# A change to a kernel

A Trainium2 kernel in raw Bass. Each change is traced through the code before it is run; then its result is given, and at the end why.

## The kernel

This version passes the check below. Parts that the changes do not touch are left out, as marked.

~~~python
from contextlib import ExitStack
import concourse.bass as bass
from concourse import mybir
import numpy as np
P = 128
ALU = mybir.AluOpType
ACT = mybir.ActivationFunctionType
AX = mybir.AxisListType
F32 = mybir.dt.float32
BF16 = mybir.dt.bfloat16
I32 = mybir.dt.int32
EPS = 1e-5
FAR = 1.0e30
SKIP = float(1 << 20)
CUTOFF = 5.0
# ... lines 16 to 23 stand in the diff
    SPECIES = table.shape[0]
    DC = D // P
    HD = 32
    HPC = P // HD
# ... lines 28 to 33 stand in the diff
    REST_P = REST // REST_J
    assert REST_P * REST_J == REST and REST_P % 16 == 0 and REST_P <= P and G % 2 == 0
    EB = 2 * P
    B = -(-E // EB)
    T = 2 * B
    FULL_T, REST_E = divmod(E, P)
    assert T == FULL_T + 1 and B % 2 == 1 and T <= P
    ctx = ExitStack()
    def sb(name, shape, dt=F32):
        return ctx.enter_context(nc.sbuf_tensor(name, shape, dt))
    def sem(name):
        return ctx.enter_context(nc.semaphore(name))
    def sems(name):
        return [sem(f"{name}{i}") for i in range(2)]
    ps = ctx.enter_context(nc.psum_tensor("ps", [P, 8, 512], F32))
    def bank(k):
        return ps[:, k, :].rearrange("p (c n) -> p c n", c=2)
    ident = sb("ident", [P, P])
    ones_mean = sb("ones_mean", [P, P])
# ... lines 53 to 58 stand in the diff
    wc_mean = sb("wc_mean", [P, 2 * DC])
    w_mix = sb("w_mix", [P, DC, D])
# ... lines 61 to 67 left out
    wd = sb("wd", [RBF + 1, D])
# ... lines 69 to 71 left out
    rows_i = sb("rows_i", [T, 3, P], I32)
    rows_f = sb("rows_f", [T, 4, P])
    cols = sb("cols", [P, 4, T])
# ... lines 75 to 100 stand in the diff
    same = sb("same", [P, 2, EB])
    neg = sb("neg", [P, 2, EB])
# ... lines 103 to 108 left out
    atT = sb("atT", [RBF + 1, EB])
    emb = sb("emb", [P, 2, EB])
# ... lines 111 to 117 stand in the diff
    ev = sb("ev", [P, 2, EB])
    den = sb("den", [P, 2, 2, EB])
    num = sb("num", [P, 2, 2, EB])
    agg = sb("agg", [P, 2, 2, EB])
    rd = sb("rd", [P, 2, 2, HPC])
    rdx = sb("rdx", [P, 2, 2, P])
# ... lines 124 to 137 stand in the diff
    s_pad = sem("pads_set")
    s_const = sem("constants_set")
# ... lines 140 to 150 left out
    s_echain = sem("edge_arithmetic")
    s_idx = sem("edge_indices_ready")
    s_hs = sem("constants_cleared")
    s_wsum = sem("weight_sums")
# ... lines 155 to 175 stand in the diff
    s_w1 = sem("node_weights_landed")
# ... lines 177 to 183 stand in the diff
    e_hot = sem("onehot_ready")
    e_same = sem("same_receiver_ready")
    e_neg = sem("restart_offset_ready")
# ... lines 187 to 197 left out
    e_atp = sem("attributes_transposed")
# ... lines 199 to 201 left out
    e_wdp = sem("filter_product")
    e_msg = sem("messages_ready")
# ... lines 204 to 210 stand in the diff
    e_ev = sem("weighted_values_ready")
    e_den = sem("denominator_ready")
    e_num = sem("numerator_ready")
    e_agg = sem("aggregate_ready")
    e_denp = sem("denominator_columns")
    e_rd = sem("reciprocal_ready")
# ... lines 217 to 220 left out
    e_z = sem("edge_z_ready")
    e_zp = sem("edge_z_transposed")
# ... lines 223 to 236 stand in the diff
    o_steps = out[0:(G - 1) * STEP, :].rearrange("(g p j) d -> g p (j d)", p=P, j=ROWS)
    x_rest = x[(G - 1) * STEP:N, :].rearrange("(p j) d -> p (j d)", j=REST_J)
    o_rest = out[(G - 1) * STEP:N, :].rearrange("(p j) d -> p (j d)", j=REST_J)
    attr_blocks = attr[0:(B - 1) * EB, :].rearrange("(b t p) r -> b p t r", t=2, p=P)
    ntype_rows = ntype.rearrange("(n a) -> n a", a=1)
    def cut_to(g_last, np_, nj):
        return (REST_P, REST_J) if g_last else (np_, nj)
    def own(eng, passed):
        eng.sem_inc(passed, 1)
    @block.sync
    def _(sp):
        with nc.allow_non_contiguous_dma(reason="bias columns, once"):
# ... lines 249 to 256 stand in the diff
                n = a.shape[0]
                full = n // P
                sp.dma_start(rows_i[0:full, k, :], a[0:full * P].rearrange("(t p) -> t p", p=P)).then_inc(s_rows, 16)
                sp.dma_start(rows_i[full:full + 1, k, 0:n - full * P],
                             a[full * P:n].rearrange("(t p) -> t p", t=1)).then_inc(s_rows, 16)
            sp.dma_start(rows_f[0:FULL_T, 3, :], weight[0:FULL_T * P].rearrange("(t p) -> t p", p=P)).then_inc(s_rows, 16)
            sp.dma_start(rows_f[FULL_T:FULL_T + 1, 3, 0:REST_E],
                         weight[FULL_T * P:E].rearrange("(t p) -> t p", t=1)).then_inc(s_rows, 16)
            sp.dma_start(w_raw[:, 0:3 * DC, :], w_qkv.rearrange("(c p) n -> p c n", p=P)).then_inc(s_w, 16)
            sp.dma_start(w_raw[:, 3 * DC:, :], w_ff.rearrange("(c p) n -> p c n", p=P)).then_inc(s_w, 16)
            sp.dma_start(bff_col[:], b_ff.rearrange("(c p) -> p c", p=P)).then_inc(s_w, 16)
            sp.dma_start(bqkv[:], b_qkv.rearrange("(c p) -> p c", p=P)).then_inc(s_w, 16)
# ... lines 269 to 295 stand in the diff
        load_attr(0, 0)
        load_attr(0, 1)
        with sp.Fori(1, (B - 1) // 2) as h:
            for par in range(2):
                load_attr(h, par)
        sp.wait_ge(e_atc, 3 * (B - 2))
        e0 = (B - 1) * EB
        sp.dma_start(at[:, 0, 0, :], attr[e0:e0 + P, :]).then_inc(e_at[0], 16)
        sp.dma_start(at[0:REST_E, 0, 1, :], attr[e0 + P:E, :]).then_inc(e_at[0], 16)
        for par in range(2):
            sp.wait_ge(n_out[par], 16 * (G // 2))
    @block.gpsimd
    def _(pool):
# ... lines 309 to 311 left out
        pool.memset(ident[:], 0.0).then_inc(s_pad, 1)
        pool.memset(neg_half[:], -0.5).then_inc(s_const, 1)
        pool.memset(ones_mean[:], 1.0 / D).then_inc(s_const, 1)
        pool.wait_ge(s_pad, 1)
# ... lines 316 to 374 stand in the diff
        def gathers(h, par):
            b = 2 * h + par
# ... lines 377 to 436 stand in the diff
            pool.tensor_copy(idx_b[:, 2, 2 * par:2 * par + 2], idx[:, b, 4:6]).then_inc(e_sci, 1)
        def scatter(h, par):
            b = 2 * h + par
            pool.wait_ge(e_sci, b + 1)
            pool.wait_ge(e_oe, 2 * (b + 1))
            own(pool, s_pool_passed)
            for t in range(2):
                pool.indirect_dma_start(out, bass.IndirectOffsetOnAxis(idx_b[:, 2, 2 * par + t:2 * par + t + 1], 0), oe[:, par, t, :], None,
# ... lines 445 to 472 stand in the diff
            pool.wait_ge(n_out[par], 16 * (G // 2))
        edge(0, 0, one=False, two=False)
        edge(0, 1, two=False)
        for par in range(2):
            edge(1, par)
        with pool.Fori(2, (B - 1) // 2) as h:
            for par in range(2):
                edge(h, par)
        L = (B - 1) // 2
        edge(L, 0, ahead=False)
        edge(L, 1, now=False, ahead=False)
        edge(L + 1, 0, now=False, ahead=False, one=False)
        pool.wait_ge(e_sc[0], 16 * 2 * (L + 1))
        pool.wait_ge(e_sc[1], 16 * 2 * L)
    @block.tensor
    def _(pe):
        mm = pe.matmul
# ... lines 490 to 503 left out
        def z_transposes(h, par, np_=P, nj=ROWS):
# ... lines 505 to 512 left out
        def z_product(h, par, np_=P, nj=ROWS):
# ... lines 514 to 528 left out
        def node(h, par, last=False):
            hn, pn = back(h, par, -1)
            if last:
                z_transposes(hn, pn, REST_P, REST_J)
            else:
                z_transposes(hn, pn)
            z_product(h, par)
        node(0, 1)
        for par in range(2):
# ... lines 538 to 543 left out
        def project(out_bank, weights, moving, done):
            for c in range(2):
                for k in range(DC):
                    last = mm(bank(out_bank)[:, c, :], wT[:, k, weights + c * P:weights + (c + 1) * P], moving[:, k, :],
                              start=k == 0, stop=k == DC - 1)
            last.then_inc(done, 1)
        def edge(h, par, now=True, one=True):
            b = 2 * h + par
            h1, p1 = back(h, par, 1)
# ... lines 553 to 566 stand in the diff
                        last = pe.transpose(bank(1)[:, c, t * P:(t + 1) * P], xs[:, par, t, c * P:(c + 1) * P], ident[:])
                last.then_inc(e_xsp, 1)
                after(pe, e_emb, b)
                for c in range(DC):
                    for t in range(2):
                        last = pe.transpose(bank(2)[:, c, t * P:(t + 1) * P], xd[:, par, t, c * P:(c + 1) * P], ident[:])
                last.then_inc(e_xdp, 1)
            if one:
                pe.wait_ge(e_den, 2 * (b1 + 1))
# ... lines 576 to 583 stand in the diff
                after(pe, e_t2, b - 1)
                project(3, 0, xdT[:, par], e_qp)
# ... lines 586 to 588 left out
            if one:
                pe.wait_ge(e_rdx, b1 + 1)
                pe.wait_ge(e_d, b1 + 1)
# ... lines 592 to 596 left out
            if now:
                after(pe, e_y, 2 * (b - 1))
                project(5, 2 * D, xsT, e_vp)
                pe.wait_ge(e_atc, 3 * (b + 1))
# ... lines 601 to 649 left out
        edge(0, 0, one=False)
        edge(0, 1)
        for par in range(2):
# ... lines 653 to 656 left out
        L = (B - 1) // 2
        edge(L, 0)
        edge(L, 1, now=False)
    @block.scalar
    def _(act):
        for k in range(DC):
            for r in range(2):
                act.wait_ge(s_wtp, 8 * k + 4 * r + 4)
                act.activation(wT[:, k, r * 512:(r + 1) * 512], ps[:, 4 + 2 * k + r, :], ACT.Copy).then_inc(s_wtc, 1)
        act.wait_ge(s_echain, 7)
        act.activation(ct[:, 3, :], ct[:, 2, :], ACT.Sin, bias=half_pi[:], scale=-float(np.pi) / CUTOFF).then_inc(s_sin, 1)
        def zT_copy(h, par):
            g = 2 * h + par
            for c in range(DC):
# ... lines 671 to 690 stand in the diff
            node(1, par)
# ... lines 692 to 700 stand in the diff
            h2, p2 = back(h, par, 2)
            b2 = 2 * h2 + p2
            if now:
                after(act, e_same, b - 1)
                after(act, e_dbc, 2 * b)
# ... lines 706 to 711 stand in the diff
                act.wait_ge(e_xdp, b + 1)
                after(act, e_z, 2 * (b - 1))
                act.activation(xdT[:, par].rearrange("p c n -> p (c n)"), ps[:, 2, :], ACT.Copy).then_inc(e_xdc, 1)
            if one:
                act.wait_ge(e_rd, b1 + 1)
                after(act, e_rdp, b1)
                act.activation(rdx[:].rearrange("p t c (h a) -> p (t c h) a", a=HD),
                               rd[:].rearrange("p t c (h a) -> p (t c h) a", a=1).to_broadcast([P, 4 * HPC, HD]), ACT.Copy).then_inc(e_rdx, 1)
            if now:
                act.wait_ge(e_qp, b + 1)
                after(act, e_prod, 2 * b)
                for c in range(2):
                    act.activation(qT[:, c, :], bank(3)[:, c, :], ACT.Identity, bias=bqkv[:, c:c + 1]).then_inc(e_q, 1)
                act.wait_ge(e_vp, b + 1)
                after(act, e_ev, b)
                for c in range(2):
# ... lines 728 to 738 stand in the diff
                act.activation(atT[:], ps[0:RBF + 1, 0, 0:EB], ACT.Copy).then_inc(e_atT, 1)
# ... lines 740 to 757 stand in the diff
            edge(1, par)
        with act.Fori(2, (B - 1) // 2) as h:
# ... lines 760 to 766 stand in the diff
    def _(dve):
        dve.memset(head_sum[:], 0.0).then_inc(s_hs, 1)
        dve.memset(half_pi[:], float(np.pi) / 2).then_inc(s_hs, 1)
# ... lines 770 to 776 stand in the diff
        dve.wait_ge(s_id, 1)
        for c in range(DC):
            dve.tensor_tensor(wc[:, c, c * P:(c + 1) * P], wc[:, c, c * P:(c + 1) * P], ident[:], ALU.add).then_inc(s_wchain, 1)
        dve.wait_ge(s_wchain, 2)
        dve.tensor_reduce(wc_mean[:], wc[:], AX.X, ALU.add).then_inc(s_wsum, 1)
        dve.tensor_reduce(bc_mean[:], bc[:], AX.X, ALU.add).then_inc(s_wsum, 1)
        dve.wait_ge(s_wsum, 2)
        dve.tensor_scalar(wc_mean[:], wc_mean[:], 1.0 / D, None, ALU.mult).then_inc(s_wsum, 1)
        dve.tensor_scalar(bc_mean[:], bc_mean[:], 1.0 / D, None, ALU.mult).then_inc(s_wsum, 1)
        dve.wait_ge(s_wsum, 4)
        for c in range(2 * DC):
            dve.tensor_scalar(wc[:, c, :], wc[:, c, :], wc_mean[:, c:c + 1], None, ALU.subtract).then_inc(s_wchain, 1)
        dve.tensor_scalar(bc[:], bc[:], bc_mean[:], None, ALU.subtract).then_inc(s_wchain, 1)
        dve.wait_ge(s_cm, 1)
        for c in range(DC):
            dve.tensor_tensor(w_mix[:, c, :], wc[:, c, :], ps[:, 0, 0:D], ALU.subtract).then_inc(s_wready, 1)
# ... lines 793 to 799 left out
        dve.tensor_scalar(ct_i[:], ct[:, 0, :], 0.5 / CUTOFF, None, ALU.mult).then_inc(s_echain, 1)
        dve.wait_ge(s_echain, 2)
        dve.tensor_copy(ct[:, 1, :], ct_i[:]).then_inc(s_echain, 1)
        dve.wait_ge(s_echain, 3)
        dve.scalar_tensor_tensor(out=ct[:, 2, :], in0=ct[:, 1, :], scalar=-2.0 * CUTOFF, in1=ct[:, 0, :], op0=ALU.mult, op1=ALU.add).then_inc(s_echain, 1)
        dve.wait_ge(s_echain, 4)
        dve.scalar_tensor_tensor(out=ct[:, 0, :], in0=ct[:, 2, :], scalar=-1.0, in1=ct[:, 2, :], op0=ALU.mult, op1=ALU.max).then_inc(s_echain, 1)
        dve.wait_ge(s_echain, 5)
        dve.tensor_scalar(ct[:, 1, :], ct[:, 0, :], -1.0, 2.0 * CUTOFF, ALU.mult, ALU.add).then_inc(s_echain, 1)
        dve.wait_ge(s_echain, 6)
        dve.tensor_tensor(ct[:, 2, :], ct[:, 0, :], ct[:, 1, :], ALU.min).then_inc(s_echain, 1)
        dve.wait_ge(s_sin, 1)
        dve.tensor_scalar(ct[:, 0, :], ct[:, 3, :], 0.5, 0.5, ALU.mult, ALU.add).then_inc(s_echain, 1)
        dve.tensor_tensor(ct[:, 1, :], cols[:, 1, :], cols[:, 2, :], ALU.is_equal).then_inc(s_echain, 1)
        dve.wait_ge(s_echain, 9)
        def pairs(a):
            return a.rearrange("p (b t) -> p b t", t=2)
# ... lines 817 to 825 stand in the diff
        dve.tensor_tensor(tab_res[:], tab[:], tab3[:, 0, :], ALU.subtract).then_inc(s_tab, 1)
        dve.wait_ge(s_tab, 2)
        dve.tensor_copy(tab3[:, 1, :], tab_res[:]).then_inc(s_tab, 1)
        dve.wait_ge(s_tab, 3)
        dve.tensor_tensor(tab[:], tab_res[:], tab3[:, 1, :], ALU.subtract).then_inc(s_tab, 1)
# ... lines 831 to 834 left out
        dve.tensor_copy(lane[:], lane_i[:]).then_inc(s_idx, 1)
        def stats(h, par, np_=P, nj=ROWS):
            g = 2 * h + par
            dve.wait_ge(n_z, g + 1)
            after(dve, n_mv, g - 1)
            for j in range(nj):
# ... lines 841 to 856 stand in the diff
                last = dve.scalar_tensor_tensor(out=yn[0:np_, par, j * D:(j + 1) * D],
                                                in0=ps[0:np_, 4 + 2 * par + j // 2, (j % 2) * D:(j % 2 + 1) * D],
                                                scalar=r1[0:np_, par, j:j + 1], in1=bc[0:np_, :], op0=ALU.mult, op1=ALU.add)
            last.then_inc(n_yy, 1)
        def final(h, par, np_=P, nj=ROWS):
            g = 2 * h + par
# ... lines 863 to 883 stand in the diff
        with dve.Fori(2, G // 2 - 1) as h:
# ... lines 885 to 892 stand in the diff
            h1, p1 = back(h, par, 1)
            b1 = 2 * h1 + p1
            if now:
                dve.wait_ge(e_bcp, b + 1)
                dve.wait_ge(e_dbc, 2 * (b + 1))
                after(dve, e_embp, b)
# ... lines 899 to 910 stand in the diff
                for c in range(2):
                    dve.wait_ge(e_q, 2 * b + c + 1)
                    dve.scalar_tensor_tensor(out=prod[:, c, :], in0=bank(4)[:, c, :], scalar=bqkv[:, 2 + c:3 + c], in1=qT[:, c, :],
                                             op0=ALU.add, op1=ALU.mult).then_inc(e_prod, 1)
            if one:
                dve.wait_ge(e_rdp, b1 + 1)
                dve.wait_ge(e_num, 2 * (b1 + 1))
                after(dve, e_ffp, b1)
                dve.tensor_tensor(oT[:], bank(6), num[:, p1], ALU.mult).then_inc(e_o, 1)
                dve.wait_ge(e_ffp, b1 + 1)
                after(dve, e_mixp, b1)
                for c in range(2):
                    dve.scalar_tensor_tensor(out=zeT[:, c, :], in0=bank(1)[:, c, :], scalar=bff_col[:, c:c + 1], in1=xdT[:, p1, c, :],
                                             op0=ALU.add, op1=ALU.add).then_inc(e_z, 1)
            if now:
# ... lines 926 to 931 left out
                for c in range(2):
                    dve.tensor_tensor_scan(out=mx[:, par, c, 1:EB + 1], data0=neg[:, par, :], data1=bank(6)[:, c, :],
                                           initial=mx[:, par, c, 0:1], op0=ALU.add, op1=ALU.max).then_inc(e_m, 1)
                dve.wait_ge(e_m, 2 * (b + 1))
                after(dve, e_ex, b)
                dve.tensor_tensor(dlt[:], bank(6), mx[:, par, :, 1:EB + 1], ALU.subtract).then_inc(e_d, 1)
                dve.wait_ge(e_wdp, b + 1)
                dve.wait_ge(e_emb, b + 1)
                dve.tensor_tensor(msg[:], bank(4), emb[:], ALU.mult).then_inc(e_msg, 1)
            if one:
                dve.wait_ge(e_zp, b1 + 1)
                for t in range(2):
                    last = dve.bn_stats(est[:, t, :], bank(0)[:, t, :])
                last.then_inc(e_st, 1)
                dve.wait_ge(e_st, b1 + 1)
# ... lines 947 to 957 stand in the diff
                for c in range(2):
                    after(dve, e_den, 2 * b)
                    dve.tensor_tensor_scan(out=den[:, par, c, :], data0=resc[:, c, :], data1=ex[:, c, :],
                                           initial=den[:, 1 - par, c, EB - 1:EB], op0=ALU.mult, op1=ALU.add).then_inc(e_den, 1)
                dve.wait_ge(e_ev, b + 1)
                after(dve, e_num, 2 * b)
                for c in range(2):
                    dve.tensor_tensor_scan(out=num[:, par, c, :], data0=resc[:, c, :], data1=ev[:, c, :],
                                           initial=num[:, 1 - par, c, EB - 1:EB], op0=ALU.mult, op1=ALU.add).then_inc(e_num, 1)
# ... lines 967 to 969 left out
                for c in range(2):
                    dve.tensor_tensor_scan(out=agg[:, par, c, :], data0=same[:, par, :], data1=msg[:, c, :],
# ... lines 972 to 982 stand in the diff
        for par in range(2):
            edge(1, par)
        with dve.Fori(2, (B - 1) // 2) as h:
            for par in range(2):
                edge(h, par)
        L = (B - 1) // 2
        edge(L, 0)
        edge(L, 1, now=False)
# ... lines 991 to 1008 left out
~~~

## The check

Each version is built for the chip and then run in the instruction-level simulator with its race detector on. The run must end, and the outputs must be finite and agree with the reference within bounds. A version can fail by a data race, a semaphore race, a deadlock, NaN or inf, wrong values, a read of memory that it has not written, or a refusal by the build. The simulator fills memory that was never written with NaN and refuses most reads of bytes that still belong to an earlier tile.

## Change 1, to the kernel above

~~~diff
--- before.py
+++ after.py
@@ -16,8 +16,8 @@
 def after(eng, sem, count):
     if not (isinstance(count, int) and count < 1):
         eng.wait_ge(sem, count)
-def back(h, par, k):
-    return h + (par - k) // 2, (par - k) % 2
+def back(h, par, k, unroll=2):
+    return h + (par - k) // unroll, (par - k) % unroll
 def build(nc, x, src, dst, attr, weight, ntype, w_qkv, b_qkv, w_ff, b_ff, table, w_dist, b_dist, w_comb, b_comb, out):
     N, D = x.shape
     E, RBF = attr.shape
@@ -28,6 +28,7 @@
     SCALE = float(1.0 / np.sqrt(HD))
     ROWS = 4
     STEP = P * ROWS
+    SLOTS = 4
     G = -(-N // STEP)
     REST = N - (G - 1) * STEP
     REST_J = 3
@@ -53,6 +54,7 @@
     head_sum = sb("head_sum", [P, P])
     lane = sb("lane", [P, 1])
     lane_i = sb("lane_i", [P, 1], I32)
+    eps_col = sb("eps_col", [P, 1])
     half_pi = sb("half_pi", [P, 1])
     neg_half = sb("neg_half", [P, ROWS])
     wc = sb("wc", [P, 2 * DC, D])
@@ -75,26 +77,27 @@
     ct = sb("ct", [P, 4, T])
     ct_i = sb("ct_i", [P, T], I32)
     idx = sb("idx", [P, B, 6], I32)
-    fcol = sb("fcol", [P, B, 4])
-    xin = sb("xin", [P, 2, ROWS * D])
+    src_i = sb("src_i", [P, T], I32)
+    fcol = sb("fcol", [P, B, 6])
+    ty_idx = sb("ty_idx", [P, SLOTS, 1], I32)
+    ty = sb("ty", [P, SLOTS, 1], I32)
+    xin = sb("xin", [P, SLOTS, ROWS * D])
     zin = sb("zin", [P, 2, ROWS * D])
     zT = sb("zT", [P, 2, DC, ROWS * P])
     stat = sb("stat", [P, 2, ROWS, 6])
     mv = sb("mv", [P, 2, ROWS, 2])
-    r1a = sb("r1a", [P, 2, ROWS])
+    sd1 = sb("sd1", [P, 2, ROWS])
     r1 = sb("r1", [P, 2, ROWS])
     yn = sb("yn", [P, 2, ROWS * D])
     junk = sb("junk", [P, ROWS, D])
     ss = sb("ss", [P, 2, ROWS])
-    r2a = sb("r2a", [P, 2, ROWS])
+    sd2 = sb("sd2", [P, 2, ROWS])
     r2 = sb("r2", [P, 2, ROWS])
     on = sb("on", [P, 2, ROWS * D])
     idx_b = sb("idx_b", [P, 3, 6], I32)
-    fcol_b = sb("fcol_b", [P, 2, 4])
+    fcol_b = sb("fcol_b", [P, 2, 6])
     xs = sb("xs", [P, 2, 2, D])
     xd = sb("xd", [P, 2, 2, D])
-    ty = sb("ty", [P, 2, 2], I32)
-    ty_f = sb("ty_f", [P, 2, 2])
     at = sb("at", [P, 2, 2, RBF])
     atc = sb("atc", [P, 2, RBF + 1])
     dbc = sb("dbc", [P, 2, EB + 1])
@@ -111,7 +114,7 @@
     msg = sb("msg", [P, 2, EB])
     mx = sb("mx", [P, 2, 2, EB + 1])
     dlt = sb("dlt", [P, 2, EB])
-    ua = sb("ua", [P, 2, EB])
+    raw = sb("raw", [P, 2, EB])
     ub = sb("ub", [P, 2, EB])
     resc = sb("resc", [P, 2, EB])
     ex = sb("ex", [P, 2, EB])
@@ -124,14 +127,11 @@
     oT = sb("oT", [P, 2, EB])
     zeT = sb("zeT", [P, 2, EB])
     est = sb("est", [P, 2, 6])
-    emv = sb("emv", [P, 2, 2])
-    er1a = sb("er1a", [P, 2])
-    er1 = sb("er1", [P, 2])
+    mom = sb("mom", [P, 4, 2])
+    er_a = sb("er_a", [P, 4])
+    er = sb("er", [P, 4])
     t2 = sb("t2", [P, 2, D])
     ye = sb("ye", [P, 2, 2, D])
-    ess = sb("ess", [P, 2])
-    er2a = sb("er2a", [P, 2])
-    er2 = sb("er2", [P, 2])
     oe = sb("oe", [P, 2, 2, D])
     s_w = sem("weights_landed")
     s_rows = sem("edge_rows_landed")
@@ -155,21 +155,25 @@
     s_tab = sem("table_parts")
     s_pool_passed = sem("pool_waits_passed")
     s_dve_passed = sem("vector_waits_passed")
-    n_x = sems("node_rows_landed")
+    n_x = [sem(f"node_rows_landed{i}") for i in range(SLOTS)]
     n_out = sems("node_rows_stored")
+    n_ty = [sem(f"type_landed{i}") for i in range(SLOTS)]
+    n_ti = sem("type_index_copied")
+    n_tf = sem("type_float")
     n_z = sem("node_z_ready")
     n_tp = sem("node_z_transposed")
     n_tc = sem("node_zT_copied")
     n_y = sem("node_product_ready")
     n_st = sem("node_stats")
     n_mv = sem("node_moments")
-    n_ra = sem("node_var_eps")
+    n_s1 = sem("node_std1")
     n_r1 = sem("node_rstd1")
     n_yy = sem("node_y_ready")
     n_ss = sem("node_squares_summed")
-    n_rb = sem("node_var2_eps")
+    n_s2 = sem("node_std2")
     n_r2 = sem("node_rstd2")
-    n_o = sem("node_output_ready")
+    n_oa = sem("node_output_scalar_half")
+    n_od = sem("node_output_vector_half")
     e_at = sems("attributes_landed")
     e_g = sems("gathers_landed")
     e_sc = sems("scatter_landed")
@@ -177,7 +181,6 @@
     e_sci = sem("scatter_indices_copied")
     e_idx = sem("block_indices_copied")
     e_fc = sem("block_columns_copied")
-    e_ty = sem("types_float")
     e_atc = sem("attributes_scaled")
     e_bcp = sem("receivers_types_broadcast")
     e_dbc = sem("receivers_copied")
@@ -204,7 +207,7 @@
     e_m0 = sem("maximum_carried")
     e_m = sem("running_maximum_ready")
     e_d = sem("score_minus_maximum")
-    e_ua = sem("maximum_before")
+    e_raw = sem("rescale_exponential")
     e_u = sem("maximum_drop")
     e_resc = sem("rescale_ready")
     e_ex = sem("exponential_ready")
@@ -223,14 +226,12 @@
     e_st = sem("edge_stats")
     e_mv = sem("edge_moments")
     e_ra = sem("edge_var_eps")
-    e_r1 = sem("edge_rstd1")
+    e_r = sem("edge_rstds")
     e_aggp = sem("aggregate_product")
     e_t2 = sem("aggregate_term_ready")
     e_mixp = sem("mix_product")
     e_y = sem("edge_y_ready")
     e_ss = sem("edge_squares_summed")
-    e_rb = sem("edge_var2_eps")
-    e_r2 = sem("edge_rstd2")
     e_oe = sem("edge_output_ready")
     block = ctx.enter_context(nc.Block())
     x_steps = x[0:(G - 1) * STEP, :].rearrange("(g p j) d -> g p (j d)", p=P, j=ROWS)
@@ -249,8 +250,8 @@
             sp.dma_start(wc[:], w_comb.rearrange("(c p) n -> p c n", p=P)).then_inc(s_w1, 16)
             sp.dma_start(bc[:], b_comb.rearrange("(a n) -> a n", a=1).to_broadcast([P, D])).then_inc(s_w1, 16)
             sp.dma_start(bff_row[:], b_ff.rearrange("(a n) -> a n", a=1).to_broadcast([P, D])).then_inc(s_w1, 16)
-            sp.dma_start(xin[:, 0, :], x_steps[0]).then_inc(n_x[0], 16)
-            sp.dma_start(xin[:, 1, :], x_steps[1]).then_inc(n_x[1], 16)
+            for g in range(SLOTS):
+                sp.dma_start(xin[:, g, :], x_steps[g]).then_inc(n_x[g], 16)
             sp.wait_ge(s_pad, 1)
             shifted = dst[1:E]
             for k, a in enumerate((src, dst, shifted)):
@@ -269,27 +270,36 @@
             sp.dma_start(wd[0:RBF, :], w_dist).then_inc(s_w, 16)
             sp.dma_start(wd[RBF:RBF + 1, :], b_dist.rearrange("(a n) -> a n", a=1)).then_inc(s_w, 16)
             sp.dma_start(tab[:], table).then_inc(s_w, 16)
-        def store(h, par, last=False):
-            sp.wait_ge(n_o, 2 * h + par + 1)
+        def load(h, q, last=False):
+            g = SLOTS * h + q
+            sp.wait_ge(n_z, g - SLOTS + 1)
             if last:
-                sp.dma_start(o_rest, on[0:REST_P, par, 0:REST_J * D]).then_inc(n_out[par], 16)
+                sp.dma_start(xin[0:REST_P, q, 0:REST_J * D], x_rest).then_inc(n_x[q], 16)
             else:
-                sp.dma_start(o_steps[2 * h + par], on[:, par, :]).then_inc(n_out[par], 16)
-        def load(h, par, last=False):
-            sp.wait_ge(n_z, 2 * h + par - 1)
+                sp.dma_start(xin[:, q, :], x_steps[g]).then_inc(n_x[q], 16)
+        def store(h, q, last=False):
+            g = SLOTS * h + q
+            sp.wait_ge(n_od, g + 1)
+            sp.wait_ge(n_oa, g + 1)
             if last:
-                sp.dma_start(xin[0:REST_P, par, 0:REST_J * D], x_rest).then_inc(n_x[par], 16)
+                sp.dma_start(o_rest, on[0:REST_P, q % 2, 0:REST_J * D]).then_inc(n_out[q % 2], 16)
             else:
-                sp.dma_start(xin[:, par, :], x_steps[2 * h + par]).then_inc(n_x[par], 16)
-        with sp.Fori(1, G // 2 - 1) as h:
-            for par in range(2):
-                load(h, par)
-                store(h - 1, par)
-        for par in range(2):
-            load(G // 2 - 1, par, last=par == 1)
-            store(G // 2 - 2, par)
-        for par in range(2):
-            store(G // 2 - 1, par, last=par == 1)
+                sp.dma_start(o_steps[g], on[:, q % 2, :]).then_inc(n_out[q % 2], 16)
+        H = G // SLOTS
+        store_at = lambda h, q, **kw: store(*back(h, q, 3, SLOTS), **kw)
+        store(0, 0)
+        for q in range(SLOTS):
+            load(1, q)
+            store_at(1, q)
+        with sp.Fori(2, H) as h:
+            for q in range(SLOTS):
+                load(h, q)
+                store_at(h, q)
+        for q in range(G % SLOTS):
+            load(H, q, last=SLOTS * H + q == G - 1)
+            store_at(H, q)
+        for g in range(G - 3, G):
+            store(g // SLOTS, g % SLOTS, last=g == G - 1)
         def load_attr(h, par):
             after(sp, e_atc, 3 * (2 * h + par - 1))
             sp.dma_start(at[:, par, :, :], attr_blocks[2 * h + par]).then_inc(e_at[par], 16)
@@ -316,59 +326,62 @@
         pool.affine_select(out=ident[:], in_=ident[:], compare_op=ALU.not_equal, fill=1.0, base=0,
                            pattern=[[-1, P]], channel_multiplier=1).then_inc(s_id, 1)
         pool.wait_ge(s_const, 4)
-        def z_add(h, par, np_=P, nj=ROWS):
-            g = 2 * h + par
-            pool.wait_ge(n_x[par], 16 * (h + 1))
+        def z_add(h, q, np_=P, nj=ROWS):
+            g = SLOTS * h + q
+            par = q % 2
+            pool.wait_ge(n_x[q], 16 * (h + 1))
             after(pool, n_tp, 2 * (g - 1))
             after(pool, n_st, g - 1)
             z = zin[0:np_, par, 0:nj * D].rearrange("p (j d) -> p j d", j=nj)
-            xx = xin[0:np_, par, 0:nj * D].rearrange("p (j d) -> p j d", j=nj)
+            xx = xin[0:np_, q, 0:nj * D].rearrange("p (j d) -> p j d", j=nj)
             bb = bff_row[0:np_, :].rearrange("p (a d) -> p a d", a=1).to_broadcast([np_, nj, D])
             pool.tensor_tensor(z, xx, bb, ALU.add).then_inc(n_z, 1)
-        def rstd1(h, par, np_=P, nj=ROWS):
-            g = 2 * h + par
-            pool.wait_ge(n_mv, g + 1)
-            after(pool, n_yy, g - 1)
+        def type_gather(h, q):
+            g = SLOTS * h + q
+            after(pool, n_ty[q], 16 * h)
             own(pool, s_pool_passed)
-            pool.tensor_scalar(r1a[0:np_, par, 0:nj], mv[0:np_, par, 0:nj, 1], 1.0, EPS, ALU.mult, ALU.add).then_inc(n_ra, 1)
-            pool.wait_ge(n_ra, g + 1)
-            pool.tensor_tensor(r1[0:np_, par, 0:nj], r1a[0:np_, par, 0:nj], neg_half[0:np_, 0:nj], ALU.pow).then_inc(n_r1, 1)
-        def rstd2(h, par, np_=P, nj=ROWS):
-            g = 2 * h + par
-            pool.wait_ge(n_ss, g + 1)
-            after(pool, n_o, g - 1)
+            pool.tensor_copy(ty_idx[:, q, :], src_i[:, g:g + 1] if isinstance(g, int) else src_i[:, bass.ds(g, 1)]).then_inc(n_ti, 1)
+            pool.wait_ge(n_ti, g + 1)
+            after(pool, n_tf, g - SLOTS + 1)
             own(pool, s_pool_passed)
-            pool.tensor_scalar(r2a[0:np_, par, 0:nj], ss[0:np_, par, 0:nj], 1.0, EPS, ALU.mult, ALU.add).then_inc(n_rb, 1)
-            pool.wait_ge(n_rb, g + 1)
-            pool.tensor_tensor(r2[0:np_, par, 0:nj], r2a[0:np_, par, 0:nj], neg_half[0:np_, 0:nj], ALU.pow).then_inc(n_r2, 1)
+            pool.indirect_dma_start(ty[:, q, :], None, ntype_rows, bass.IndirectOffsetOnAxis(ty_idx[:, q, :], 0)).then_inc(n_ty[q], 16)
+        def type_float(h, q):
+            g = SLOTS * h + q
+            pool.wait_ge(n_ty[q], 16 * (h + 1))
+            own(pool, s_pool_passed)
+            pool.tensor_copy(fcol[:, 2 * h + q // 2, 4 + q % 2:5 + q % 2], ty[:, q, :]).then_inc(n_tf, 1)
+        def node(h, q, last=False):
+            if last:
+                z_add(h, q, REST_P, REST_J)
+            else:
+                z_add(h, q)
+            type_float(*back(h, q, 2, SLOTS))
+            type_gather(h, q)
         pool.iota(lane_i[:], [[0, 1]], base=0, channel_multiplier=1).then_inc(s_lane, 1)
         pool.wait_ge(s_w1, 16 * 3)
         z_add(0, 0)
         z_add(0, 1)
-        rstd1(0, 0)
-        def node(h, par, last=False):
-            hn, pn = back(h, par, -1)
-            if last:
-                z_add(hn, pn, REST_P, REST_J)
-            else:
-                z_add(hn, pn)
-            rstd1(h, par)
-            hb, pb = back(h, par, 1)
-            rstd2(hb, pb)
-        node(0, 1)
-        for par in range(2):
-            node(1, par)
-        with pool.Fori(2, G // 2 - 1) as h:
-            for par in range(2):
-                node(h, par)
-        node(G // 2 - 1, 0, last=True)
-        rstd1(G // 2 - 1, 1, REST_P, REST_J)
-        rstd2(G // 2 - 1, 0)
-        rstd2(G // 2 - 1, 1, REST_P, REST_J)
+        pool.wait_ge(s_idx, 1)
+        type_gather(0, 0)
+        type_gather(0, 1)
+        H = G // SLOTS
+        for q in range(2, SLOTS):
+            node(0, q)
+        for q in range(SLOTS):
+            node(1, q)
+        with pool.Fori(2, H) as h:
+            for q in range(SLOTS):
+                node(h, q)
+        for q in range(G % SLOTS):
+            node(H, q, last=SLOTS * H + q == G - 1)
+        for g in range(G - 2, G):
+            type_float(g // SLOTS, g % SLOTS)
+        pool.wait_ge(n_tf, G)
         def indices(h, par):
             b = 2 * h + par
-            after(pool, e_g[par], 96 * h)
+            after(pool, e_g[par], 64 * h)
             after(pool, e_bcp, b - 1)
+            after(pool, e_atc, 3 * (b - 1))
             own(pool, s_pool_passed)
             pool.tensor_copy(idx_b[:, par, :], idx[:, b, :]).then_inc(e_idx, 1)
             pool.tensor_copy(fcol_b[:, par, :], fcol[:, b, :]).then_inc(e_fc, 1)
@@ -377,60 +390,32 @@
             pool.wait_ge(e_idx, b + 1)
             after(pool, e_xsp, b - 1)
             after(pool, e_xdp, b - 1)
-            after(pool, e_ty, b - 1)
             own(pool, s_pool_passed)
             for t in range(2):
                 pool.indirect_dma_start(xs[:, par, t, :], None, x, bass.IndirectOffsetOnAxis(idx_b[:, par, t:t + 1], 0)).then_inc(e_g[par], 16)
                 pool.indirect_dma_start(xd[:, par, t, :], None, x, bass.IndirectOffsetOnAxis(idx_b[:, par, 2 + t:3 + t], 0)).then_inc(e_g[par], 16)
-                pool.indirect_dma_start(ty[:, par, t:t + 1], None, ntype_rows,
-                                        bass.IndirectOffsetOnAxis(idx_b[:, par, t:t + 1], 0)).then_inc(e_g[par], 16)
-        def float_types(h, par):
-            b = 2 * h + par
-            pool.wait_ge(e_g[par], 96 * (h + 1))
-            after(pool, e_bcp, b - 1)
-            own(pool, s_pool_passed)
-            pool.tensor_copy(ty_f[:, par, :], ty[:, par, :]).then_inc(e_ty, 1)
-        def scale_attr(h, par, partial=False):
-            b = 2 * h + par
-            after(pool, e_atp, b)
-            pool.wait_ge(e_at[par], 16 * (h + (2 if partial else 1)))
-            pool.wait_ge(e_fc, b + 1)
-            own(pool, s_pool_passed)
-            for t in range(2):
-                pool.tensor_scalar(atc[:, t, 0:RBF], at[:, par, t, :], fcol_b[:, par, t:t + 1], None, ALU.mult).then_inc(e_atc, 1)
-            pool.tensor_copy(atc[:, :, RBF], fcol_b[:, par, 0:2]).then_inc(e_atc, 1)
         def drop(h, par):
             b = 2 * h + par
             pool.wait_ge(e_m, 2 * (b + 1))
             pool.wait_ge(e_m0, b + 1)
-            pool.wait_ge(e_neg, b + 1)
-            nb = neg[:, par, :].rearrange("p (a n) -> p a n", a=1).to_broadcast([P, 2, EB])
-            pool.tensor_tensor(ua[:], mx[:, par, :, 0:EB], nb, ALU.add).then_inc(e_ua, 1)
-            pool.wait_ge(e_ua, b + 1)
-            after(pool, e_resc, b)
-            pool.tensor_tensor(ub[:], ua[:], mx[:, par, :, 1:EB + 1], ALU.subtract).then_inc(e_u, 1)
+            after(pool, e_raw, b)
+            pool.tensor_tensor(ub[:], mx[:, par, :, 0:EB], mx[:, par, :, 1:EB + 1], ALU.subtract).then_inc(e_u, 1)
         def weigh(h, par):
             b = 2 * h + par
             pool.wait_ge(e_ex, b + 1)
             pool.wait_ge(e_v, 2 * (b + 1))
             after(pool, e_num, 2 * b)
             pool.tensor_tensor(ev[:], ex[:], vT[:], ALU.mult).then_inc(e_ev, 1)
-        def edge_rstd1(h, par):
+        def rstds(h, par):
             b = 2 * h + par
-            pool.wait_ge(e_mv, 2 * (b + 1))
-            after(pool, e_y, 2 * b)
+            after(pool, e_mv, 2 * (min(b, B) if isinstance(b, int) else b))
+            after(pool, e_ss, 2 * (b - 1))
+            after(pool, e_y, 2 * (b - 1))
+            after(pool, e_oe, 2 * (b - 2))
             own(pool, s_pool_passed)
-            pool.tensor_scalar(er1a[:], emv[:, :, 1], 1.0, EPS, ALU.mult, ALU.add).then_inc(e_ra, 1)
-            pool.wait_ge(e_ra, b + 1)
-            pool.tensor_tensor(er1[:], er1a[:], neg_half[:, 0:2], ALU.pow).then_inc(e_r1, 1)
-        def edge_rstd2(h, par):
-            b = 2 * h + par
-            pool.wait_ge(e_ss, 2 * (b + 1))
-            after(pool, e_oe, 2 * b)
-            own(pool, s_pool_passed)
-            pool.tensor_scalar(er2a[:], ess[:], 1.0, EPS, ALU.mult, ALU.add).then_inc(e_rb, 1)
-            pool.wait_ge(e_rb, b + 1)
-            pool.tensor_tensor(er2[:], er2a[:], neg_half[:, 0:2], ALU.pow).then_inc(e_r2, 1)
+            pool.tensor_scalar(er_a[:], mom[:, :, 1], 1.0, EPS, ALU.mult, ALU.add).then_inc(e_ra, 1)
+            pool.wait_ge(e_ra, b)
+            pool.tensor_tensor(er[:], er_a[:], neg_half[:], ALU.pow).then_inc(e_r, 1)
         def scatter_indices(h, par):
             b = 2 * h + par
             own(pool, s_pool_passed)
@@ -445,28 +430,22 @@
                                         bounds_check=N - 1, oob_is_err=False).then_inc(e_sc[par], 16)
         def edge(h, par, now=True, ahead=True, one=True, two=True):
             hn, pn = back(h, par, -1)
-            h1, p1 = back(h, par, 1)
             h2, p2 = back(h, par, 2)
-            if now:
-                float_types(h, par)
-                scale_attr(h, par, partial=not ahead)
             if ahead:
                 indices(hn, pn)
+                gathers(hn, pn)
+            if now:
+                drop(h, par)
+            if one or two:
+                rstds(h, par)
             if two:
-                edge_rstd2(h2, p2)
                 after(pool, e_sc[p2], 16 * 2 * h2)
+                own(pool, s_pool_passed)
                 scatter_indices(h2, p2)
-            if ahead:
-                gathers(hn, pn)
+            if now:
+                weigh(h, par)
             if two:
                 scatter(h2, p2)
-            if now:
-                drop(h, par)
-            if one:
-                edge_rstd1(h1, p1)
-            if now:
-                weigh(h, par)
-        pool.wait_ge(s_idx, 1)
         indices(0, 0)
         gathers(0, 0)
         for par in range(2):
@@ -553,14 +532,13 @@
             b1 = 2 * h1 + p1
             if now:
                 pe.wait_ge(e_fc, b + 1)
-                pe.wait_ge(e_ty, b + 1)
                 after(pe, e_st, b - 1)
                 for t in range(2):
                     pe.transpose(ps[:, 0, t * P:(t + 1) * P], fcol_b[:, par, 2 + t:3 + t].to_broadcast([P, P]), ident[:])
                 for t in range(2):
-                    last = pe.transpose(ps[:, 0, EB + t * P:EB + (t + 1) * P], ty_f[:, par, t:t + 1].to_broadcast([P, P]), ident[:])
+                    last = pe.transpose(ps[:, 0, EB + t * P:EB + (t + 1) * P], fcol_b[:, par, 4 + t:5 + t].to_broadcast([P, P]), ident[:])
                 last.then_inc(e_bcp, 1)
-                pe.wait_ge(e_g[par], 96 * (h + 1))
+                pe.wait_ge(e_g[par], 64 * (h + 1))
                 after(pe, e_z, 2 * (b - 1))
                 for c in range(DC):
                     for t in range(2):
@@ -576,8 +554,8 @@
                 after(pe, e_rd, b1)
                 for t in range(2):
                     for c in range(DC):
-                        o = (2 * t + c) * HPC
-                        last = mm(ps[:, 7, o:o + HPC], den[:, p1, c, t * P:(t + 1) * P], ident[:, 0:P:HD], start=True, stop=True)
+                        o = (2 * t + c) * P
+                        last = pe.transpose(ps[:, 7, o:o + P], den[:, p1, c, t * P:(t + 1) * P], ident[:])
                 last.then_inc(e_denp, 1)
             if now:
                 pe.wait_ge(e_xdc, b + 1)
@@ -671,20 +649,43 @@
                 act.wait_ge(n_tp, 2 * g + c + 1)
                 after(act, n_y, 2 * (g - 1))
                 act.activation(zT[:, par, c, :], ps[:, 2 * par + c, :], ACT.Copy).then_inc(n_tc, 1)
+        def std1(h, par, np_=P, nj=ROWS):
+            g = 2 * h + par
+            act.wait_ge(n_mv, g + 1)
+            after(act, n_r1, g - 1)
+            act.activation(sd1[0:np_, par, 0:nj], mv[0:np_, par, 0:nj, 1], ACT.Sqrt, bias=eps_col[0:np_, :]).then_inc(n_s1, 1)
         def squares(h, par, np_=P, nj=ROWS):
             g = 2 * h + par
             act.wait_ge(n_yy, g + 1)
-            after(act, n_rb, g - 1)
-            after(act, n_ss, g)
+            after(act, n_s2, g)
             for j in range(nj):
                 last = act.activation(junk[0:np_, j, :], yn[0:np_, par, j * D:(j + 1) * D], ACT.Square,
                                       scale=float(D ** -0.5), accum_out=ss[0:np_, par, j:j + 1])
             last.then_inc(n_ss, 1)
+            act.wait_ge(n_ss, g + 1)
+            after(act, n_r2, g - 1)
+            act.activation(sd2[0:np_, par, 0:nj], ss[0:np_, par, 0:nj], ACT.Sqrt, bias=eps_col[0:np_, :]).then_inc(n_s2, 1)
+        def final(h, par, np_=P):
+            g = 2 * h + par
+            act.wait_ge(n_r2, g + 1)
+            after(act, n_out[par], 16 * h)
+            for j in range(2):
+                last = act.activation(on[0:np_, par, j * D:(j + 1) * D], yn[0:np_, par, j * D:(j + 1) * D], ACT.Copy,
+                                      scale=r2[0:np_, par, j:j + 1])
+            last.then_inc(n_oa, 1)
         zT_copy(0, 0)
+        std1(0, 0)
         zT_copy(0, 1)
+        std1(0, 1)
         squares(0, 0)
-        def node(h, par):
-            zT_copy(*back(h, par, -1))
+        def node(h, par, last=False):
+            hn, pn = back(h, par, -1)
+            zT_copy(hn, pn)
+            if last:
+                std1(hn, pn, REST_P, REST_J)
+            else:
+                std1(hn, pn)
+            final(*back(h, par, 1))
             squares(h, par)
         node(0, 1)
         for par in range(2):
@@ -692,9 +693,11 @@
         with act.Fori(2, G // 2 - 1) as h:
             for par in range(2):
                 node(h, par)
-        node(G // 2 - 1, 0)
+        node(G // 2 - 1, 0, last=True)
+        final(G // 2 - 1, 0)
         squares(G // 2 - 1, 1, REST_P, REST_J)
-        def edge(h, par, now=True, one=True, two=True):
+        final(G // 2 - 1, 1, REST_P)
+        def edge(h, par, now=True, one=True, two=True, partial=False):
             b = 2 * h + par
             h1, p1 = back(h, par, 1)
             b1 = 2 * h1 + p1
@@ -706,6 +709,12 @@
                 act.activation(dbc[:, par, 0:1], dbc[:, 1 - par, EB:EB + 1], ACT.Copy).then_inc(e_dbc, 1)
                 act.wait_ge(e_bcp, b + 1)
                 act.activation(dbc[:, par, 1:EB + 1], ps[:, 0, 0:EB], ACT.Copy).then_inc(e_dbc, 1)
+                act.wait_ge(e_at[par], 16 * (h + (2 if partial else 1)))
+                act.wait_ge(e_fc, b + 1)
+                after(act, e_atp, b)
+                for t in range(2):
+                    act.activation(atc[:, t, 0:RBF], at[:, par, t, :], ACT.Copy, scale=fcol_b[:, par, t:t + 1]).then_inc(e_atc, 1)
+                act.activation(atc[:, :, RBF], fcol_b[:, par, 0:2], ACT.Copy).then_inc(e_atc, 1)
                 act.wait_ge(e_xsp, b + 1)
                 after(act, e_vp, b)
                 act.activation(xsT[:].rearrange("p c n -> p (c n)"), ps[:, 1, :], ACT.Copy).then_inc(e_xsc, 1)
@@ -728,11 +737,10 @@
                     act.activation(vT[:, c, :], bank(5)[:, c, :], ACT.Identity, bias=bqkv[:, 4 + c:5 + c]).then_inc(e_v, 1)
             if two:
                 act.wait_ge(e_y, 2 * (b2 + 1))
-                after(act, e_rb, b2)
+                after(act, e_ra, b2 + 1)
                 after(act, e_ss, 2 * b2)
-                act.wait_ge(n_ss, G)
-                for t in range(2):
-                    act.activation(junk[:, t, :], ye[:, p2, t, :], ACT.Square, scale=float(D ** -0.5), accum_out=ess[:, t:t + 1]).then_inc(e_ss, 1)
+                for t in range(2):
+                    act.activation(junk[:, t, :], ye[:, p2, t, :], ACT.Square, scale=float(D ** -0.5), accum_out=mom[:, 2 + t, 1:2]).then_inc(e_ss, 1)
             if now:
                 act.wait_ge(e_atp, b + 1)
                 after(act, e_wdp, b)
@@ -740,18 +748,18 @@
                 act.wait_ge(e_embp, b + 1)
                 after(act, e_msg, b)
                 act.activation(emb[:].rearrange("p c n -> p (c n)"), ps[:, 2, :], ACT.Copy).then_inc(e_emb, 1)
-            if two:
-                act.wait_ge(e_r2, b2 + 1)
-                after(act, e_sc[p2], 32 * h2)
-                for t in range(2):
-                    act.activation(oe[:, p2, t, :], ye[:, p2, t, :], ACT.Copy, scale=er2[:, t:t + 1]).then_inc(e_oe, 1)
             if now:
                 act.wait_ge(e_u, b + 1)
-                after(act, e_num, 2 * b)
-                act.activation(resc[:], ub[:], ACT.Exp, scale=SCALE).then_inc(e_resc, 1)
+                after(act, e_resc, b)
+                act.activation(raw[:], ub[:], ACT.Exp, scale=SCALE).then_inc(e_raw, 1)
                 act.wait_ge(e_d, b + 1)
                 after(act, e_ev, b)
                 act.activation(ex[:], dlt[:], ACT.Exp, scale=SCALE).then_inc(e_ex, 1)
+            if two:
+                act.wait_ge(e_r, b2 + 2)
+                after(act, e_sc[p2], 32 * h2)
+                for t in range(2):
+                    act.activation(oe[:, p2, t, :], ye[:, p2, t, :], ACT.Copy, scale=er[:, 2 + t:3 + t]).then_inc(e_oe, 1)
         edge(0, 0, one=False, two=False)
         edge(0, 1, two=False)
         for par in range(2):
@@ -760,7 +768,7 @@
             for par in range(2):
                 edge(h, par)
         L = (B - 1) // 2
-        edge(L, 0)
+        edge(L, 0, partial=True)
         edge(L, 1, now=False)
         edge(L + 1, 0, now=False, one=False)
     @block.vector
@@ -770,7 +778,9 @@
         for a in (mx, den, num, agg):
             dve.memset(a[:, 1], 0.0).then_inc(s_hs, 1)
         dve.memset(dbc[:, 1, EB:EB + 1], -5.0).then_inc(s_hs, 1)
-        dve.wait_ge(s_hs, 7)
+        dve.memset(eps_col[:], EPS).then_inc(s_hs, 1)
+        dve.memset(mom[:], 1.0).then_inc(s_hs, 1)
+        dve.wait_ge(s_hs, 9)
         for q in range(HPC):
             dve.memset(head_sum[q * HD:(q + 1) * HD, q * HD:(q + 1) * HD], 1.0).then_inc(s_hs, 1)
         dve.wait_ge(s_w1, 16 * 3)
@@ -817,9 +827,10 @@
         dve.scalar_tensor_tensor(out=fcol[:, :, 0:2], in0=pairs(cols[:, 3, :]), scalar=CUTOFF, in1=pairs(ct[:, 0, :]), op0=ALU.is_lt, op1=ALU.mult).then_inc(s_echain, 1)
         dve.scalar_tensor_tensor(out=idx[:, :, 4:6], in0=pairs(ct[:, 1, :]), scalar=SKIP, in1=pairs(cols[:, 1, :]), op0=ALU.mult, op1=ALU.add).then_inc(s_echain, 1)
         dve.tensor_copy(fcol[:, :, 2:4], pairs(cols[:, 1, :])).then_inc(s_echain, 1)
+        dve.tensor_scalar(src_i[:], cols[:, 0, :], 0.0, None, ALU.max).then_inc(s_echain, 1)
         for k in range(2):
             dve.tensor_scalar(idx[:, :, 2 * k:2 * k + 2], pairs(cols[:, k, :]), 0.0, None, ALU.max).then_inc(s_echain, 1)
-        dve.wait_ge(s_echain, 14)
+        dve.wait_ge(s_echain, 15)
         dve.wait_ge(s_w, 16 * 7)
         dve.tensor_copy(tab3[:, 0, :], tab[:]).then_inc(s_tab, 1)
         dve.wait_ge(s_tab, 1)
@@ -841,16 +852,28 @@
                 last = dve.bn_stats(stat[0:np_, par, j, :], zin[0:np_, par, j * D:(j + 1) * D])
             last.then_inc(n_st, 1)
             dve.wait_ge(n_st, g + 1)
-            after(dve, n_ra, g - 1)
+            after(dve, n_s1, g - 1)
             own(dve, s_dve_passed)
             for j in range(nj):
                 last = dve.bn_aggr(mv[0:np_, par, j, :], stat[0:np_, par, j, :])
             last.then_inc(n_mv, 1)
+        def rstd1(h, par, np_=P, nj=ROWS):
+            g = 2 * h + par
+            dve.wait_ge(n_s1, g + 1)
+            after(dve, n_yy, g - 1)
+            dve.reciprocal(r1[0:np_, par, 0:nj], sd1[0:np_, par, 0:nj]).then_inc(n_r1, 1)
+        def rstd2(h, par, np_=P, nj=ROWS):
+            g = 2 * h + par
+            dve.wait_ge(n_s2, g + 1)
+            after(dve, n_od, g - 1)
+            after(dve, n_oa, g - 1)
+            dve.reciprocal(r2[0:np_, par, 0:nj], sd2[0:np_, par, 0:nj]).then_inc(n_r2, 1)
         def y(h, par, np_=P, nj=ROWS):
             g = 2 * h + par
             dve.wait_ge(n_r1, g + 1)
             after(dve, n_ss, g - 1)
-            after(dve, n_o, g - 1)
+            after(dve, n_od, g - 1)
+            after(dve, n_oa, g - 1)
             for j in range(nj):
                 if j % 2 == 0:
                     dve.wait_ge(n_y, 2 * g + j // 2 + 1)
@@ -863,21 +886,24 @@
             dve.wait_ge(n_r2, g + 1)
             dve.wait_ge(n_yy, g + 1)
             after(dve, n_out[par], 16 * h)
-            for j in range(nj):
+            for j in range(2, nj):
                 last = dve.tensor_scalar(on[0:np_, par, j * D:(j + 1) * D], yn[0:np_, par, j * D:(j + 1) * D],
                                          r2[0:np_, par, j:j + 1], None, ALU.mult)
-            last.then_inc(n_o, 1)
+            last.then_inc(n_od, 1)
         stats(0, 0)
+        rstd1(0, 0)
         stats(0, 1)
         y(0, 0)
         def node(h, par, last=False):
+            rstd1(h, par)
+            rstd2(*back(h, par, 1))
             hn, pn = back(h, par, -1)
             if last:
                 stats(hn, pn, REST_P, REST_J)
             else:
                 stats(hn, pn)
+            final(*back(h, par, 1))
             y(h, par)
-            final(*back(h, par, 1))
         node(0, 1)
         for par in range(2):
             node(1, par)
@@ -885,8 +911,11 @@
             for par in range(2):
                 node(h, par)
         node(G // 2 - 1, 0, last=True)
+        rstd1(G // 2 - 1, 1, REST_P, REST_J)
+        rstd2(G // 2 - 1, 0)
+        final(G // 2 - 1, 0)
         y(G // 2 - 1, 1, REST_P, REST_J)
-        final(G // 2 - 1, 0)
+        rstd2(G // 2 - 1, 1, REST_P, REST_J)
         final(G // 2 - 1, 1, REST_P, REST_J)
         def edge(h, par, now=True, one=True):
             b = 2 * h + par
@@ -899,12 +928,11 @@
                 dve.tensor_scalar(hot[0:SPECIES, :], ps[0:SPECIES, 0, EB:2 * EB], lane[0:SPECIES, 0:1], None, ALU.is_equal).then_inc(e_hot, 1)
                 dve.tensor_tensor(same[:, par, :], dbc[:, par, 1:EB + 1], dbc[:, par, 0:EB], ALU.is_equal).then_inc(e_same, 1)
                 dve.wait_ge(e_same, b + 1)
-                after(dve, e_ua, b - 1)
                 dve.tensor_scalar(neg[:, par, :], same[:, par, :], -1.0, FAR, ALU.add, ALU.mult).then_inc(e_neg, 1)
             if one:
                 dve.wait_ge(e_denp, b1 + 1)
                 after(dve, e_rdx, b1)
-                dve.reciprocal(rd[:].rearrange("p t c h -> p (t c h)"), ps[:, 7, 0:4 * HPC]).then_inc(e_rd, 1)
+                dve.reciprocal(rd[:].rearrange("p t c h -> p (t c h)"), ps[:, 7, :].rearrange("p (a f) -> p a f", f=HD)[:, :, 0]).then_inc(e_rd, 1)
             if now:
                 dve.wait_ge(e_kp, b + 1)
                 after(dve, e_attp, b)
@@ -947,11 +975,16 @@
                 after(dve, e_ra, b1)
                 own(dve, s_dve_passed)
                 for t in range(2):
-                    dve.bn_aggr(emv[:, t, :], est[:, t, :]).then_inc(e_mv, 1)
+                    dve.bn_aggr(mom[:, t, :], est[:, t, :]).then_inc(e_mv, 1)
                 dve.wait_ge(e_aggp, b1 + 1)
                 after(dve, e_y, 2 * b1)
                 dve.tensor_tensor(t2[:], bank(3), bc[:].rearrange("p (a d) -> p a d", a=1).to_broadcast([P, 2, D]), ALU.add).then_inc(e_t2, 1)
             if now:
+                dve.wait_ge(e_raw, b + 1)
+                after(dve, e_num, 2 * b)
+                dve.scalar_tensor_tensor(out=resc[:], in0=raw[:], scalar=1.0,
+                                         in1=same[:, par, :].rearrange("p (a n) -> p a n", a=1).to_broadcast([P, 2, EB]),
+                                         op0=ALU.min, op1=ALU.mult).then_inc(e_resc, 1)
                 dve.wait_ge(e_resc, b + 1)
                 dve.wait_ge(e_ex, b + 1)
                 after(dve, e_denp, b - 1)
@@ -972,11 +1005,11 @@
                                            initial=agg[:, 1 - par, c, EB - 1:EB], op0=ALU.mult, op1=ALU.add).then_inc(e_agg, 1)
             if one:
                 dve.wait_ge(e_mixp, b1 + 1)
-                dve.wait_ge(e_r1, b1 + 1)
+                dve.wait_ge(e_r, b1 + 1)
                 dve.wait_ge(e_t2, b1 + 1)
                 after(dve, e_oe, 2 * (b1 - 1))
                 for t in range(2):
-                    dve.scalar_tensor_tensor(out=ye[:, p1, t, :], in0=bank(5)[:, t, :], scalar=er1[:, t:t + 1], in1=t2[:, t, :],
+                    dve.scalar_tensor_tensor(out=ye[:, p1, t, :], in0=bank(5)[:, t, :], scalar=er[:, t:t + 1], in1=t2[:, t, :],
                                              op0=ALU.mult, op1=ALU.add).then_inc(e_y, 1)
         edge(0, 0, one=False)
         edge(0, 1)
~~~

### Trace

1. The diff in order:
   - `back` gains `unroll`.
   - `SLOTS = 4`, and `eps_col`, `src_i`, `ty_idx`, `raw`, `mom`, `er_a`, `er`, `sd1`, `sd2` are new. `xin` has four slots, and `fcol` and `fcol_b` are six wide.
   - Semaphores `n_ty`, `n_ti`, `n_tf`, `n_s1`, `n_s2`, `n_oa`, `n_od`, `e_raw` and `e_r` are new.
   - SP loads four slots ahead and stores three steps behind.
   - Pool gathers types during the node phase, and `rstds` merges both edge normalisations.
   - PE transposes whole `den` tiles into bank 7.
   - ACT takes the square roots, half of `final`, and the attribute scaling; its `oe` write moves to the end.
   - DVE takes the reciprocals and the `resc` product.

2. Do the trip counts fit? The asserts give T = 2B with B odd, so T is 2 mod 4. N and E are not printed. `REST_J = 3` and the asserts suit, for instance, G = T = 98, B = 49, and these numbers serve below. H = 24 and G % 4 = 2. Loads run 0..3, 4..7, 8..95, 96, 97, with `last` at q = 1. Stores run 0, then 1..4, 5..92, 93, 94, then 95..97. Each step is loaded and stored once.

3. Can SP stall? `store(0, 0)` precedes load 4 and waits for n_od 1 and n_oa 1. DVE `final(0)` sits in node 1 after `stats(2)`, which needs slot 2, loaded at the start. In a middle trip load g follows store g-4, whose final needs z(g-2), already loaded. `sp.wait_ge(n_z, g - SLOTS + 1)` covers the slot's previous reader. No cycle.

4. Node cycle between ACT and DVE. ACT node g runs zT_copy(g+1), std1(g+1), final(g-1), squares(g). DVE runs rstd1(g), rstd2(g-1), stats(g+1), final(g-1), y(g). rstd1(g) needs ACT's std1(g) and rstd2(g-1) needs squares(g-1), both from ACT node g-1. std1(g+1) needs stats(g+1), placed after them. In the tail, final(96) comes before y(97) on DVE and before squares(97) on ACT. The order holds.

5. Node buffers. `mv` is rewritten after n_s1 g-1, `sd1` after n_r1 g-1, `ss` after n_s2 g, `sd2` after n_r2 g-1. `r2` and `yn` wait on both n_od and n_oa at g-1. `on` waits n_out in both writers, and the store waits for both halves. With three rows at the rest, ACT writes 0 and 1 and DVE writes row 2. `eps_col` is memset before `dve.wait_ge(s_hs, 9)`; the increments are head_sum, half_pi, four arrays, dbc, eps_col and mom, which is nine. ACT first reads it after n_mv, later on DVE.

6. Types. `s_echain` stands at 9 before the changed group, which adds fcol, idx, fcol, src_i, idx, idx, reaching 15; the wait says 15. `s_idx` follows it, and Pool waits for `s_idx` before its first read of `src_i`. Gather g rewrites `ty_idx` after `n_ty[q]` reaches 16h, and `ty` after n_tf g-3. The float copy lands at block 2h + q//2, column 4 + q%2, which is g//2 and g%2, matching the two tiles of a block. With 98 steps all 98 columns are filled, and `pool.wait_ge(n_tf, G)` stands before `indices`. Could T exceed G and leave columns unwritten? The dimensions' lines are not printed and no printed assert decides; nothing shown establishes this fault.

7. `fcol_b[:, par]` is now read by PE and ACT. `indices(b')` waits e_bcp b'-1 and e_atc 3(b'-1), which cover block b'-2 for both readers. Four gathers of 16 give 64, and every e_g wait uses a multiple of 64. ACT's attribute copy waits e_at, e_fc and e_atp; `partial=True` at B-1 asks for 16(L+2), matching its two DMAs.

8. `rstds` at b = 1 is the first call; e_ra and e_r become 1. At b it waits e_mv 2b, meaning moments of b-1, and e_ss 2(b-1), meaning squares of b-2. DVE rewrites `mom[:, 0:2]` after e_ra b-1, and ACT rewrites `mom[:, 2:4]` after e_ra b2+1 = b-1. Old `er` readers are covered by e_y 2(b-1) and e_oe 2(b-2). Consumers ask e_r for b1+1 = b and b2+2 = b. At b = B+1 the `min` keeps the e_mv request at 2B, while e_y asks 2B and e_ss asks 2B, all reachable. The first two squared columns hold the memset 1.0, so no NaN enters.

9. Is there a cycle in edge b? Pool runs gathers(b+1), drop, rstds, weigh, scatter. ACT produces `e_ss` before `raw`; DVE produces e_mv before waiting for e_raw. Pool's drop precedes rstds, so ACT reaches `raw` and `ex` before `oe`. weigh precedes scatter, so DVE's wait for e_ev is met without `oe`. None closes a cycle.

10. The removed ACT wait on e_num had also protected `ex` from the den scan of b-1. Does `after(act, e_resc, b)` replace it? No, because `resc` comes before that scan. However, the `ex` write waits e_d b+1, and DVE passed `dve.wait_ge(e_denp, b1 + 1)` before e_d; PE had waited e_den 2b for that. The scan is complete. `resc` itself waits e_num 2b on DVE. The lost `e_ua` wait no longer matters: Pool does not read `neg`. For `mx`, e_raw of b-1 follows e_u, hence the drop of b-1.

11. Values of the new rescale. Within one receiver the maximum does not fall, so raw ≤ 1 and `same` = 1 keep it. At a new receiver `min` with 1 comes before the product with 0, so the result is zero. Overflow in `raw` would need a score fall of about 500 at SCALE 0.177; nothing printed suggests such scores.

12. Bank 7: four outputs of 128 fp32 at offsets 0, 128, 256, 384 fill exactly 512. The view with f = 32 takes 16 columns, index (2t+c)·4 + head, the order of `rd`. Rewriting waits e_rd b1. Node-phase reads precede e_den on DVE. The Trainium skill's PSUM page sets a bank at 512 fp32 and lets VectorE read at element alignment, so the strided fp32 read is legal. No Pool operand lies in PSUM.

13. `junk` loses `act.wait_ge(n_ss, G)`, yet `squares` for G-1 itself waits n_ss G before its Sqrt. Growth in SBUF is chiefly 8 KiB for `xin`, small against the roughly 208 KiB usable.

14. No fault follows from the printed lines. The riskiest access is ACT's rewrite of `ex` after the e_num wait went, closed by `dve.wait_ge(e_denp, b1 + 1)` ahead of e_d. The forecast is a pass, with residual doubt about the unprinted dimensions and left-out lines.

Verdict before the run: it passes the check (chance of passing: 84 in 100).

### Result

The version passed the check.

## Why change 1 passed

A near version deadlocked:

~~~text
DeadlockException: Deadlock detected!
simulate(): machine quiescent with 5 timeline(s) still parked — deadlock:
  The program has branches, so an instruction said to be still to come may never run.
  Core 0: PL is stuck at I-972 (EventSemaphore, just before kernel.py:416): edge_moments (Sem201) is 98 and must be >= 100. Everything found on this core that adds to it has run; DVE I-3360 (BNStatsAggregate, kernel.py:978) is the last in program order.
  Core 0: SP is stuck at I-3382 (EventSemaphore): barrier_Pool_Activation_PE_DVE_SP_release (Sem97) is 0 and must be >= 1. PL I-3385 (EventSemaphore) would add 4, but comes 16 instructions after I-972, where PL is stuck.
[cut]
~~~

From that version to this one:

~~~diff
--- before.py
+++ after.py
@@ -409,5 +409,5 @@
         def rstds(h, par):
             b = 2 * h + par
-            after(pool, e_mv, 2 * b)
+            after(pool, e_mv, 2 * (min(b, B) if isinstance(b, int) else b))
             after(pool, e_ss, 2 * (b - 1))
             after(pool, e_y, 2 * (b - 1))
~~~

The place most likely to break is the last Pool call, `edge(L + 1, 0, now=False, ahead=False, one=False)`. It keeps `two=True`, so it still enters the merged `rstds`. The message's 98 and 100 fit B = 49 and L = 24, which makes b = 50, one past B.

DVE increments `e_mv` twice per block inside `if one:`. Its last edge is `edge(L, 1, now=False)`, so the total is 2 × 49 = 98. The near version waited for `2 * b` = 100. Its message says Pool is stuck because `edge_moments` is 98 and must be at least 100, and that everything adding to it has run, `BNStatsAggregate` being the last. SP then waits only for a barrier release that Pool would have issued later.

In this version `min(b, B)` asks for 98. Inside the Fori loop b is not a Python int, so 2b stays; there b never passes B. The other waits at b = 50 are reachable: `e_ss` 98, `e_y` 98, `e_oe` 96.

The last call has new squares but no new moments. It reuses the old `mom[:, 0:2]` and needs only columns 2 and 3. The deciding rule, that a wait must not exceed all increments that will ever run, comes from the code and the message.

On a chip. No chip run of this version is shown, and a pass in the simulator leaves that open.

The trace in hindsight. The forecast was right. Step 8 decided it: it evaluated `rstds` at b = B + 1, saw that the `min` holds the `e_mv` request at 2B, and checked `e_y` and `e_ss` at the same trip. Recounting gives 98 for all three. Step 9 closed only the steady-state cycle; the tail rested on step 8. Step 2 took B = 49 as an example, and the message's 98 agrees with it. Steps 2 and 6 left T against G open because the dimensions are not printed; the pass settles that for this input. Step 11's view that scores stay below that bound was a guess about data.

To carry over. When two per-block computations with different lags are merged into one routine, evaluate each of its waits at the drain call where only the later one still has work, and compare it with the producer's final total.
